# A change to a kernel

A Trainium2 kernel in raw Bass. Each change is traced through the code before it is run; then its result is given, and at the end why.

## The inputs

From the reference program:

~~~python
kernel_name = 'mk_gnn_preln_d4_gnn_r16_704b61'
~~~

The reference program's inputs, by name, type and shape:

~~~text
x: float32 [512, 512]
src: int32 [16384]
dst: int32 [16384]
edge_type_2: int32 [16384]
edge_weight: float32 [16384]
node_vec1: float32 [512, 1]
L0_gnn_W_gcn: float32 [2, 512, 512]
L0_gnn_b_gcn: float32 [2, 512]
L0_gnn_W_mlp: float32 [2, 512, 512]
L0_gnn_b_mlp: float32 [2, 512]
L1_gnn_f_w1: float32 [64, 16]
L1_gnn_f_b1: float32 [16]
L1_gnn_f_w2: float32 [16, 16]
L1_gnn_f_b2: float32 [16]
L1_gnn_s1_w: float32 [4, 16, 512]
L1_gnn_s1_b: float32 [4, 512]
L1_gnn_b1_w: float32 [4, 16, 512]
L1_gnn_b1_b: float32 [4, 512]
L1_gnn_wq: float32 [4, 512, 512]
L1_gnn_bq: float32 [4, 512]
L1_gnn_wk: float32 [4, 512, 512]
L1_gnn_bk: float32 [4, 512]
L1_gnn_wv: float32 [4, 512, 512]
L1_gnn_bv: float32 [4, 512]
L1_gnn_wo: float32 [4, 512, 512]
L1_gnn_bo: float32 [4, 512]
L1_gnn_s2_w: float32 [4, 16, 512]
L1_gnn_s2_b: float32 [4, 512]
L1_gnn_b2_w: float32 [4, 16, 512]
L1_gnn_b2_b: float32 [4, 512]
L1_gnn_m_w1: float32 [4, 512, 512]
L1_gnn_m_b1: float32 [4, 512]
L1_gnn_m_w2: float32 [4, 512, 512]
L1_gnn_m_b2: float32 [4, 512]
L2_gnn_W: float32 [512, 512]
L2_gnn_b: float32 [512]
L2_gnn_diffusion_weights: float32 [4]
L3_gnn_basis1: float32 [30, 512, 512]
L3_gnn_att1: float32 [2, 30]
L3_gnn_gate_w1: float32 [2, 512, 1]
L3_gnn_root1: float32 [512, 512]
L3_gnn_bias1: float32 [512]
L3_gnn_basis2: float32 [30, 512, 512]
L3_gnn_att2: float32 [2, 30]
L3_gnn_gate_w2: float32 [2, 512, 1]
L3_gnn_root2: float32 [512, 512]
L3_gnn_bias2: float32 [512]
~~~

## The kernel

This version passes the check below. Parts that the changes do not touch are left out, as marked.

~~~python
from contextlib import ExitStack
import concourse.bass as bass
from concourse import mybir
ALU = mybir.AluOpType
ACT = mybir.ActivationFunctionType
AX = mybir.AxisListType
F32 = mybir.dt.float32
F32R = mybir.dt.float32r
I32 = mybir.dt.int32
I16 = mybir.dt.int16
U8 = mybir.dt.uint8
P = 128
NODES = 512
D = 512
NT = NODES // P
KT = D // P
# ... lines 17 to 21 left out
HEADS = 4
DH = D // HEADS
BLOCKS = 4
# ... lines 25 to 28 left out
BSLOTS = 3
STEPS = 3
RING = 7
EPS = 1e-5
SCALE = DH ** -0.5
NOEDGE = -1e30
MAGIC = 1.5 * 2 ** 23
TURN = 6.283185
class Tiles:
    def __init__(self, names, base, banks=RING):
        self.at = {n: j for j, n in enumerate(names)}
        self.base, self.n, self.banks = base, len(names), banks
        self.end = base + len(names)
# ... lines 42 to 62 stand in the diff
            return ctx.enter_context(nc.sbuf_tensor(name, shape, dt))
        def sem(name):
            return top.enter_context(nc.semaphore(name))
        pre = Tiles(["tab", "flag", "z1", "z2"], 0)
        mid = Tiles(["deg", "dinv"], pre.end)
        n0 = Tiles([(s, l, t) for l in range(2) for s in ("G", "U", "H") for t in range(4)], mid.end)
        cnt = Tiles([("C", j) for j in range(NT)], n0.end)
        order1 = l1_order()
        n1 = Tiles(order1, cnt.end)
        assert n1.n % RING == 0
        PER = n1.n
# ... lines 74 to 88 left out
        mask = sb("mask", [P, NT, NODES])
# ... lines 90 to 92 left out
        sel = sb("sel", [P, 7, P], F32R)
# ... lines 94 to 98 left out
        minus_loww = sb("minus_loww", [P, 1])
        half = sb("half", [P, NT])
        hasedge = sb("hasedge", [P, NT])
        rinv = sb("rinv", [P, NT])
        stats = sb("stats", [P, NT, 6])
        mv = sb("mv", [P, NT, 2])
# ... lines 105 to 113 stand in the diff
        gwh = sb("gwh", [P, 2, KT, 2], F32R)
        gwl = sb("gwl", [P, 2, KT, 2], F32R)
        ge = sb("ge", [P, 2 * NT])
        gate = sb("gate", [P, 2 * NT])
        att = sb("att", [P, 2, 2, BASES])
        bas = sb("bas", [P, BSLOTS, D])
        macc = sb("macc", [P, 2, D])
        wraw = [sb(f"wraw{s}", [P, KT, D]) for s in range(2)]
        wh = [sb(f"wh{s}", [P, KT, D], F32R) for s in range(3)]
        wl = [sb(f"wl{s}", [P, KT, D], F32R) for s in range(3)]
# ... lines 124 to 127 left out
        brow = sb("brow", [P, D], F32R, ctx=cg)
# ... lines 129 to 167 left out
        hb_h = [sb(f"hb_h{i}", [P, NT, D], F32R, ctx=ec) for i in range(2)]
        hb_l = [sb(f"hb_l{i}", [P, NT, D], F32R, ctx=ec) for i in range(2)]
        D2 = sb("D2", [P, NODES], ctx=ec)
        xn0 = mask
        slope = sb("slope", [P, 2, D], ctx=ec)
        hv = sb("hv", [P, 2, D], ctx=ec)
        dg = sb("dg", [P, 4, NT], ctx=ec)
        diag = sb("diag", [P, NT, P], ctx=ec)
        ec.close()
# ... lines 177 to 182 stand in the diff
        vm_l = sb("vm_l", [P, NT, D], F32R, ctx=c1)
        qk_h = sb("qk_h", [P, 2, NODES], F32R, ctx=c1)
        qk_l = sb("qk_l", [P, 2, NODES], F32R, ctx=c1)
        PT_h = sb("PT_h", [P, NT, NODES], F32R, ctx=c1)
        PT_l = sb("PT_l", [P, NT, NODES], F32R, ctx=c1)
        oT_h = sb("oT_h", [P, HEADS, NODES], F32R, ctx=c1)
        oT_l = sb("oT_l", [P, HEADS, NODES], F32R, ctx=c1)
# ... lines 190 to 197 left out
        y2 = sb("y2", [P, NT, D], ctx=c2)
# ... lines 199 to 213 left out
        y3 = sb("y3", [P, NT, D], ctx=c3y)
# ... lines 215 to 218 left out
        c3.close()
        ring = top.enter_context(nc.psum_tensor("ring", [P, RING, 512], F32))
        edge_ps = [[ring[:, 4 - 3 * (m % 2) + j, :] for j in range(3)] for m in range(NT)]
        const_ready = sem("const_ready")
        const_step = sem("const_step")
# ... lines 224 to 229 stand in the diff
        hi_ready = sem("hi_ready")
        table_ready = sem("table_ready")
        whi_ready = sem("whi_ready")
        flags_ready = sem("flags_ready")
        dst_ready = sem("dst_ready")
# ... lines 235 to 257 left out
        ln_mv = sem("ln_mv")
        ln_var = sem("ln_var")
        ln_rstd = sem("ln_rstd")
        ln_xn = sem("ln_xn")
# ... lines 262 to 272 left out
        brow_ready = sem("brow_ready")
        exp_ready = sem("exp_ready")
        rden_ready = sem("rden_ready")
        probs_ready = sem("probs_ready")
# ... lines 277 to 284 left out
        def rows(ap):
            return ap.rearrange("(t p) n -> p t n", p=P)
        W1 = 4
# ... lines 288 to 314 left out
        def _(sp):
# ... lines 316 to 352 left out
            def bases(c, g):
                l, k = (c // KT, c % KT) if isinstance(c, int) else (1, c - KT)
                for s in range(BSLOTS):
                    sp.wait_ge(basis_used, c * BASES + (g * BSLOTS + (s + 1)))
                    src = l3["basis"][l][bass.ds(g * BSLOTS + s, 1), bass.ds(k * P, P), :]
# ... lines 358 to 364 left out
            for c in range(KT):
# ... lines 366 to 369 left out
                if c == 1:
                    sp.wait_ge(pass_act, 2 * NT)
                    sp.wait_ge(pass_dve, NT)
                    for r in range(2):
                        sp.dma_start(ct_d[r], CT[r][:]).then_inc(ct_stored, 16)
# ... lines 375 to 378 left out
            def block_loads(i, nxt, last):
# ... lines 380 to 383 left out
                if not last:
                    sp.wait_ge(brow_ready, i + 1)
                    load_biases(nxt)
                with sp.Fori(EARLY // 2, EARLY) as g:
                    bases(c, g)
                load_cond(nxt, 1, i * 2 + 3)
                with sp.Fori(EARLY, GROUPS) as g:
                    bases(c, g)
                if not last:
# ... lines 393 to 401 stand in the diff
            for t in range(NT):
                sp.wait_ge(tile_taken, n3.base + n3.at[("R", 1, t)] + 1)
                sp.dma_start(out_d[t * P:(t + 1) * P, :], x[:, t, :]).then_inc(out_stored, 16)
            sp.wait_ge(out_stored, 16 * NT)
        @block.gpsimd
        def _(pool):
            g = nc.gpsimd
            for clear in (bias_raw, fw2, cb, craw, braw, ones, half, zero_l, minus_low, minus_loww, ident, quarter):
                v = clear[:].bitcast(F32) if clear is zero_l else clear[:]
                last = g.memset(v, 1.0 if clear is ones else -0.5 if clear is half else 0.0)
            last.then_inc(const_step, 1)
# ... lines 413 to 415 left out
            g.affine_select(out=craw[:, 0, :], in_=craw[:, 0, :], compare_op=ALU.not_equal, fill=1.0, base=-98,
                            pattern=[[0, D]], channel_multiplier=1).then_inc(cond_clear, 1)
# ... lines 418 to 439 left out
            def low_weight(w, s, r):
                pool.wait_ge(weight_hi, w + 1)
                g.tensor_tensor(wl[s][:], wraw[r][:], wh[s][:].bitcast(F32), ALU.subtract).then_inc(weight_lo, 1)
            def inverse_root(n, t):
                pool.wait_ge(ln_var, n + 1)
                g.tensor_tensor(rstd[:, t:t + 1], ve[:, t:t + 1], half[:, 0:1], ALU.pow).then_inc(ln_rstd, 1)
            for w in range(2):
                low_weight(w, slot(w), w % 2)
            for t in range(NT):
                inverse_root(t, t)
            pool.wait_ge(deg_step, 1)
            g.tensor_tensor(dg[:, 2, :], dg[:, 1, :], half[:], ALU.pow).then_inc(deg_pool, 1)
            for w in range(2, W1 + 2):
# ... lines 453 to 473 stand in the diff
        def _(act):
            a = nc.scalar
            def high_weight(w, s, r, half_w, freed, following):
                if following is not None:
                    if not (isinstance(w, int) and w == 0):
# ... lines 479 to 481 left out
                if freed is not None:
                    act.wait_ge(tile_ready, freed)
                a.activation(wh[s][:], wraw[r][:], ACT.Copy).then_inc(weight_hi, 1)
# ... lines 485 to 489 left out
            def bank(T, name):
                return ring[:, T.bank(name), :]
            def high(T, base, name, out, func=ACT.Copy, **kw):
                act.wait_ge(tile_ready, base + (T.at[name] + 1))
                src = bank(T, name)
                if len(out.shape) == 3:
                    src = src.rearrange("p (a b) -> p a b", a=out.shape[1])
                a.activation(out, src, func, **kw).then_inc(hi_ready, 1)
            act.dma_start(wraw[0][:], weight_source(0)).then_inc(weight_loaded[0], 16)
            act.wait_ge(emb_step, 4)
            a.activation(rnd[:], noise[:], ACT.Sin, scale=TURN).then_inc(emb_act, 1)
            act.wait_ge(tile_ready, pre.base + pre.at["tab"] + 1)
            a.activation(whiT[:], ring[:, pre.bank("tab"), 3 * P:4 * P], ACT.Copy).then_inc(whi_ready, 1)
# ... lines 503 to 507 left out
            for m in range(NT):
                bits = act.value_load(turn_bits[0:1, m:m + 1], min_val=0, max_val=2 ** TURNS - 1)
                with act.Fori(0, TURNS) as q:
                    with act.If(((bits >> q) & 1) > 0):
                        for u in range(BODY):
# ... lines 513 to 515 left out
                            for r in range(1, scaled_by_act(u)):
                                last = a.activation(ohd[:, s, r, :], ohd[:, s, 0, :].bitcast(F32), ACT.Copy,
                                                    scale=scales[r][:, e])
# ... lines 519 to 530 left out
            for l in range(2):
# ... lines 532 to 538 left out
                for t in range(NT):
                    act.wait_ge(tile_ready, n0.base + n0.at[("H", l, t)] + 1)
                    if t >= 2 or l:
                        act.wait_ge(leaky_ready, 4 * l + t - 1)
                    a.activation(slope[:, t % 2, :], bank(n0, ("H", l, t)), ACT.Copy, scale=0.01).then_inc(slope_ready, 1)
# ... lines 544 to 549 left out
            def block_highs(i, last):
                b = i * PER + n1.base
                def hi(name, out, func=ACT.Copy):
                    high(n1, b, name, out, func)
                def hwi(j, freed):
                    if last:
                        hw(W1 + 6 * i + j)
                    else:
                        high_weight(i * 6 + (W1 + j), j % 3, j % 2, i * 3 + (W1 // 2 + j // 2), freed,
                                    block_weight(i + (j + 1) // 6, (j + 1) % 6))
# ... lines 560 to 592 stand in the diff
                hwi(7, after(("M", KT - 1)))
            with act.Fori(0, BLOCKS - 1) as i:
                block_highs(i, False)
            block_highs(BLOCKS - 1, True)
            hw(W3 + 1)
            for t in range(NT):
                high(n2, n2.base, ("T", t), y2T_h[:, :, t * P:(t + 1) * P])
# ... lines 600 to 611 left out
            for l in range(2):
                act.wait_ge(tile_ready, n3.base + n3.at[("g", l)] + 1)
                a.activation(ge[:], ring[:, n3.bank(("g", l)), 0:2 * NT], ACT.Exp, scale=-1.0).then_inc(gate_exp, 1)
                act.wait_ge(gate_step, l + 1)
                for r in range(2):
                    for t in range(NT):
                        high(n3, n3.base, ("Z", l, r, t), Z_h[:, r, t, :], ACT.Identity,
                             scale=gate[:, 2 * t + r:2 * t + r + 1])
# ... lines 620 to 626 left out
        def _(dve):
# ... lines 628 to 630 left out
            def bank(T, name):
                return ring[:, T.bank(name), :]
            def ready(T, base, name):
                dve.wait_ge(tile_ready, base + (T.at[name] + 1))
            def taken(T, base, name):
                dve.wait_ge(tile_taken, base + (T.at[name] + 1))
            def low(T, base, name, hi_count, out, hi, func=None, scalar=None):
                dve.wait_ge(hi_ready, hi_count + 1)
                src = bank(T, name)
                if len(out.shape) == 3:
                    src = src.rearrange("p (a b) -> p a b", a=out.shape[1])
# ... lines 642 to 646 left out
            def hold():
                v.memset(pace[:, holds[0]:holds[0] + 1], 0.0)
                holds[0] += 1
            def norm_stats(src, t, n):
                v.bn_stats(stats[:, t, :], src).then_inc(ln_stats, 1)
                dve.wait_ge(ln_stats, n + 1)
                hold()
                v.bn_aggr(mv[:, t, :], stats[:, t, :]).then_inc(ln_mv, 1)
                dve.wait_ge(ln_mv, n + 1)
                v.tensor_scalar(ve[:, t:t + 1], mv[:, t, 1:2], EPS, None, ALU.add).then_inc(ln_var, 1)
            def normalise(out, src, t, n):
                dve.wait_ge(ln_rstd, n + 1)
                v.tensor_scalar(out, src, mv[:, t, 0:1], rstd[:, t:t + 1], ALU.subtract, ALU.mult).then_inc(ln_xn, 1)
# ... lines 660 to 732 left out
            def clear_mix(c):
                if not (isinstance(c, int) and c == 0):
                    dve.wait_ge(mix_stored, c * 16)
                v.memset(macc[:], 0.0).then_inc(mix_clear, 1)
# ... lines 737 to 781 left out
            def mix_some(count):
                for c, g, s in mixes[:count]:
                    if g == s == 0:
                        clear_mix(c)
                    mix_at(c, g, s)
                del mixes[:count]
# ... lines 788 to 836 left out
            for j in range(NT):
# ... lines 838 to 844 left out
                v.tensor_tensor(ctmp[2][:], C, Csum[:, j, :], ALU.add).then_inc(tile_taken, 1)
# ... lines 846 to 863 left out
            for k in range(STEPS):
                v.tensor_scalar(rdw[:, k, :], rinv[:], dw[:, k + 1:k + 2], None, ALU.mult).then_inc(l2_step, 1)
            for t in range(NT):
                norm_stats(x[:, t, :], t, NT + t)
            for t in range(NT):
                normalise(xl[:, t, :], x[:, t, :], t, NT + t)
                dve.wait_ge(ln_xn, NT + t + 1)
# ... lines 871 to 894 stand in the diff
                def value(t):
                    lo(("v", t), vm_l[:, t, :], vm_h[:, t, :])
# ... lines 897 to 973 stand in the diff
                    lo(("M", m), vm_l[:, m, :], vm_h[:, m, :], func=ALU.max, scalar=0.0)
                    mix_some(1)
                split_cond(1, i * 2 + 3)
# ... lines 977 to 991 stand in the diff
                c = slice(t * P, (t + 1) * P)
                low(n2, n2.base, ("T", t), hi2[("T", t)], y2T_l[:, :, c], y2T_h[:, :, c])
            base = STEPS + NT + 1
            for t in range(NT):
                dve.wait_ge(hi_ready, hi2[("A", 0, t)] + 1)
                v.tensor_scalar(acc2[:, t, :], bank(n2, ("A", 0, t)), dw[:, 0:1], None, ALU.mult).then_inc(l2_step, 1)
                low(n2, n2.base, ("A", 0, t), hi2[("A", 0, t)], cur_l[:, 0, t, :], cur_h[:, 0, t, :])
            for k in range(1, STEPS + 1):
                for t in range(NT):
# ... lines 1001 to 1006 left out
                    ins = v.scalar_tensor_tensor(acc2[:, t, :], bank(n2, name), rdw[:, k - 1, t:t + 1], acc2[:, t, :], ALU.mult, ALU.add)
                    if k < STEPS:
                        ins.then_inc(l2_step, 1)
                        low(n2, n2.base, name, hi2[name], cur_l[:, k % 2, t, :], cur_h[:, k % 2, t, :], func=ALU.mult,
                            scalar=rinv[:, t:t + 1])
                    else:
                        ins.then_inc(tile_taken, 1)
            for t in range(NT):
                taken(n2, n2.base, ("A", STEPS, t))
                v.scalar_tensor_tensor(x[:, t, :], acc2[:, t, :], 0.0, x[:, t, :], ALU.max, ALU.add).then_inc(l2_step, 1)
# ... lines 1017 to 1026 stand in the diff
                low(n3, n3.base, ("T", t), hi3[("T", t)], hT_l[0][:, :, c], hT_h[0][:, :, c])
            for r in range(2):
                dve.wait_ge(c_hi, r + 1)
                v.tensor_tensor(C_l[:, r, :, :], Cr[r][:], f(C_h[:, r, :, :]), ALU.subtract).then_inc(c_ready, 1)
            for l in range(2):
                dve.wait_ge(gate_exp, l + 1)
                v.tensor_scalar(gate[:], ge[:], 1.0, None, ALU.add).then_inc(tile_taken, 1)
                taken(n3, n3.base, ("g", l))
                v.reciprocal(gate[:], gate[:]).then_inc(gate_step, 1)
# ... lines 1036 to 1041 left out
                for t in range(NT):
# ... lines 1043 to 1045 left out
                    else:
                        ready(n3, n3.base, name)
                        v.tensor_tensor(x[:, t, :], x[:, t, :], bank(n3, name), ALU.add).then_inc(tile_taken, 1)
        @block.tensor
        def _(pe):
            te = nc.tensor
            def begin(T, base, name):
                j = T.at[name]
                if j >= RING or not isinstance(base, int):
                    pe.wait_ge(tile_taken, base + (j - RING + 1))
                elif j == 0:
                    pe.wait_ge(tile_taken, base)
                return ring[:, T.bank(name), :]
            def taken(T, base, name):
                pe.wait_ge(tile_taken, base + (T.at[name] + 1))
            def multiply(out, pairs):
                for n, (l, r) in enumerate(pairs):
                    last = te.matmul(out, l, r, start=n == 0, stop=n == len(pairs) - 1)
                return last
            def three(lh, ll, rh, rl):
                return [(lh, rh), (lh, rl), (ll, rh)]
            def cols(ap, k, m):
                return ap[:, k, m * P:(m + 1) * P]
            def bias_to_rows(j, rows_ap):
                return (sel[:, j, :], rows_ap[:])
            def bias_to_columns(j, rows_ap, m):
                return (rows_ap[:, m * P:(m + 1) * P], sel[:, j:j + 1, :].broadcast_to([P, NT, P]))
            def transposes(out, ins):
                for n, ap in enumerate(ins):
                    last = te.transpose(out[:, n * P:(n + 1) * P], ap, ident[:])
                return last
# ... lines 1077 to 1127 left out
            for j in range(NT):
                last = te.matmul(out[:, j * P:(j + 1) * P], ones[:], diag[:, j, :], start=True, stop=True)
# ... lines 1130 to 1133 left out
            for l in range(2):
                B = n0.base
# ... lines 1136 to 1153 left out
                for t in range(NT):
                    out = begin(n0, B, ("H", l, t))
                    multiply(out, [bias_to_rows(2 * l + 1, bias_rows)]
                             + [p for k in range(KT) for p in three(cols(uh, k, t), cols(ul, k, t), wh[s][:, k, :], wl[s][:, k, :])]
                             ).then_inc(tile_ready, 1)
            for j in range(NT):
                out = begin(cnt, cnt.base, ("C", j))
                transposes(out, [cols(Csum, m, j) for m in range(NT)]).then_inc(tile_ready, 1)
            pe.wait_ge(tile_taken, n1.base)
            pe.wait_ge(emb_step, 9)
            with pe.Fori(0, BLOCKS) as i:
                b = i * PER + n1.base
                def weight(j):
                    pe.wait_ge(weight_lo, i * 6 + (W1 + j + 1))
                    return wh[j % 3], wl[j % 3]
                def done(name):
                    taken(n1, b, name)
                def tile(name, pairs):
                    multiply(begin(n1, b, name), pairs).then_inc(tile_ready, 1)
                def condition(s, t):
                    n = "ab".index(s)
                    if t == 0:
                        pe.wait_ge(cond_ready, i * 2 + (n + 1))
                    tile(("S" + s, t), [(stk[:, t * P:(t + 1) * P], cond[:, 2 * n, :])])
                    tile(("B" + s, t), [(stk[:, t * P:(t + 1) * P], cond[:, 2 * n + 1, :])])
                def transpose_rows(s, t):
# ... lines 1180 to 1185 stand in the diff
                def columns_product(name, m, w, rh, rl, bias):
                    tile((name, m), [bias_to_columns(bias, brow, m)] + [p for k in range(KT) for p in
# ... lines 1188 to 1242 stand in the diff
                transposes(begin(n2, B, ("T", t)), [cols(y2, t, k) for k in range(KT)]).then_inc(tile_ready, 1)
            pe.wait_ge(weight_lo, W2 + 1)
            s = slot(W2)
            for t in range(NT):
                taken(n2, B, ("T", t))
                multiply(begin(n2, B, ("A", 0, t)), [bias_to_rows(4, bias_rows)] + [p for k in range(KT) for p in
                         three(cols(y2T_h, k, t), cols(y2T_l, k, t), wh[s][:, k, :], wl[s][:, k, :])]).then_inc(tile_ready, 1)
            pe.wait_ge(l2_step, STEPS + NT + 1)
            for k in range(1, STEPS + 1):
                c = (k - 1) % 2
                taken(n2, B, ("A", k - 1, NT - 1))
                for t in range(NT):
                    multiply(begin(n2, B, ("A", k, t)), [p for m in range(NT) for p in
                             ((cols(adj_r, m, t), cur_h[:, c, m, :]), (cols(adj_r, m, t), cur_l[:, c, m, :]))]).then_inc(tile_ready, 1)
            B = n3.base
            for t in range(NT):
                pe.wait_ge(y_ready, NT + t + 1)
                transposes(begin(n3, B, ("T", t)), [cols(y3, t, k) for k in range(KT)]).then_inc(tile_ready, 1)
            for l in range(2):
# ... lines 1262 to 1264 left out
                for t in range(NT):
                    last = multiply(out[:, 2 * t:2 * t + 2], [p for k in range(KT) for p in
                                    three(cols(h, k, t), cols(hl, k, t), gwh[:, l, k, :], gwl[:, l, k, :])])
                last.then_inc(tile_ready, 1)
# ... lines 1269 to 1279 left out
                for m in range(NT):
                    if l == 0:
                        pairs = [bias_to_columns(5, bias_rows, m)]
# ... lines 1283 to 1285 left out
                    else:
                        pairs = [bias_to_rows(6, bias_rows)]
# ... lines 1288 to 1290 left out
                    multiply(begin(n3, B, ("R", l, m)), pairs).then_inc(tile_ready, 1)
# ... lines 1292 to 1301 left out
def kernel(**inputs):
    import numpy as _np
    import concourse.bacc as _bacc
    from concourse import mybir as _mybir
    from concourse.bass_utils import run_bass_kernel_spmd as _run
    nc = _bacc.Bacc("TRN2", target_bir_lowering=False, num_devices=1)
    arrays, d = {}, {}
    for name in _INS:
        a = _np.ascontiguousarray(inputs[name])
        arrays[f"in_{name}"] = a
        d[name] = nc.dram_tensor(f"in_{name}", a.shape, _mybir.dt.from_np(a.dtype), kind="ExternalInput").ap()
# ... lines 1313 to 1322 stand in the diff
~~~

## The check

Each version is built for the chip and then run in the instruction-level simulator with its race detector on. The run must end, and the outputs must be finite and agree with the reference within bounds. A version can fail by a data race, a semaphore race, a deadlock, NaN or inf, wrong values, a read of memory that it has not written, or a refusal by the build. The simulator fills memory that was never written with NaN and refuses most reads of bytes that still belong to an earlier tile.

## Change 1, to the kernel above

~~~diff
--- before.py
+++ after.py
@@ -42,21 +42,21 @@
     def bank(self, name):
         return self.at[name] % self.banks
 def l1_order():
-    o = []
     ln = lambda s, t: [("S" + s, t), ("B" + s, t)]
-    o += ln("a", 0) + ln("a", 1) + [("Ta", 0)] + ln("a", 2) + [("v", 0), ("Ta", 1)] + ln("a", 3)
-    o += [("v", 1), ("Ta", 2), ("v", 2), ("Ta", 3), ("v", 3)]
-    for h in range(HEADS):
-        o += [("q", h), ("k", h)]
-        if h:
-            o += [("PT", h - 1, m) for m in range(NT)] + [("PV", h - 1)]
-        o += [("s", h, j) for j in range(NT)]
-    o += [("PT", HEADS - 1, m) for m in range(NT)] + [("PV", HEADS - 1)]
-    o += [("o", 0)] + ln("b", 0) + [("o", 1)] + ln("b", 1) + [("Tb", 0), ("o", 2)] + ln("b", 2)
+    scores = lambda h: [("s", h, j) for j in range(NT)]
+    PT = lambda h: [("PT", h, m) for m in range(NT)]
+    o = ln("a", 0) + ln("a", 1) + [("Ta", 0)] + ln("a", 2) + [("Ta", 1), ("v", 0)] + ln("a", 3)
+    o += [("Ta", 2), ("v", 1), ("Ta", 3)]
+    o += [("q", 0), ("k", 0), ("v", 2)] + scores(0) + [("q", 1), ("k", 1), ("v", 3)] + scores(1)
+    for h in range(2, HEADS):
+        o += PT(h - 2) + [("q", h), ("k", h), ("PV", h - 2)] + scores(h)
+    for h in range(HEADS - 2, HEADS):
+        o += PT(h) + [("PV", h)]
+    o += [("o", 0), ("o", 1)] + ln("b", 0) + ln("b", 1) + [("Tb", 0), ("o", 2)] + ln("b", 2)
     o += [("Tb", 1), ("o", 3)] + ln("b", 3) + [("Tb", 2), ("Tb", 3)]
     o += [("M", m) for m in range(KT)] + [("X", t) for t in range(NT)]
     return o
-def program(nc, x_d, src_d, dst_d, type_d, w_d, noise_d, l0, l1, l2, l3, out_d, mix_d, ct_d):
+def program(nc, x_d, src_d, dst_d, type_d, w_d, noise_d, l0, l1, l2, l3, out_d, mix_d, ct_d, x_s):
     top = ExitStack()
     with top:
         def sb(name, shape, dt=F32, ctx=top):
@@ -105,9 +105,9 @@
         ve = sb("ve", [P, NT])
         rstd = sb("rstd", [P, NT])
         pace = sb("pace", [P, 64])
-        nmin = sb("nmin", [P, NT])
-        rsum = sb("rsum", [P, NT])
-        rden = sb("rden", [P, NT])
+        nmin = sb("nmin", [P, 2, NT])
+        rsum = sb("rsum", [P, 2, NT])
+        rden = sb("rden", [P, 2, NT])
         dw = sb("dw", [P, STEPS + 1])
         rdw = sb("rdw", [P, STEPS, NT])
         gw = sb("gw", [P, 2, KT, 2])
@@ -177,6 +177,7 @@
         c1 = ExitStack()
         xl = sb("xl", [P, NT, D], ctx=c1)
         yp = sb("yp", [P, NT, D], ctx=c1)
+        probs_of = [yp, x]
         yT_h = sb("yT_h", [P, KT, NODES], F32R, ctx=c1)
         yT_l = sb("yT_l", [P, KT, NODES], F32R, ctx=c1)
         vm_h = sb("vm_h", [P, NT, D], F32R, ctx=c1)
@@ -224,6 +225,7 @@
         sel_step = sem("sel_step")
         small_loaded = sem("small_loaded")
         x_loaded = sem("x_loaded")
+        x_stored = sem("x_stored")
         edges_loaded = sem("edges_loaded")
         tile_ready = sem("tile_ready")
         tile_taken = sem("tile_taken")
@@ -393,9 +395,13 @@
                     bases(c + 1, 0)
                 store_mix(c)
             load_biases(0)
+            sp.wait_ge(tile_taken, n0.end)
+            sp.dma_start(rows(x_s), x[:]).then_inc(x_stored, 16)
             with sp.Fori(0, BLOCKS - 1) as i:
                 block_loads(i, i + 1, False)
             block_loads(BLOCKS - 1, BLOCKS - 1, True)
+            sp.wait_ge(tile_taken, n1.base + (BLOCKS - 1) * PER + n1.at[("PT", HEADS - 1, NT - 1)] + 1)
+            sp.dma_start(x[:], rows(x_s)).then_inc(x_loaded, 16)
             sp.wait_ge(tile_taken, n2.base)
             for r in range(2):
                 sp.dma_start(Cr[r][:], ct_d[r]).then_inc(ct_loaded, 16)
@@ -453,21 +459,24 @@
                 low_weight(w, slot(w), w % 2)
             for t in range(NT):
                 inverse_root(NT + t, t)
+            for t in range(NT):
+                inverse_root(2 * NT + t, t)
             with pool.Fori(0, BLOCKS) as i:
-                for t in range(NT):
-                    inverse_root(i * 8 + (8 + t), t)
                 for j in (2, 3, 4):
                     low_weight(i * 6 + (W1 + j), j % 3, j % 2)
                 for t in range(NT):
                     inverse_root(i * 8 + (12 + t), t)
-                for j in (5, 6, 7):
+                for j in (5, 6):
                     low_weight(i * 6 + (W1 + j), j % 3, j % 2)
+                for t in range(NT):
+                    inverse_root(i * 8 + (16 + t), t)
+                low_weight(i * 6 + (W1 + 7), 7 % 3, 7 % 2)
             low_weight(W3 + 1, slot(W3 + 1), (W3 + 1) % 2)
             for t in range(NT):
-                inverse_root(40 + t, t)
+                inverse_root(44 + t, t)
             low_weight(W3 + 2, slot(W3 + 2), (W3 + 2) % 2)
             for t in range(NT):
-                inverse_root(44 + t, t)
+                inverse_root(48 + t, t)
             for w in range(W3 + 3, W3 + 6):
                 low_weight(w, slot(w), w % 2)
         @block.scalar
@@ -560,33 +569,53 @@
                 def after(name):
                     return b + (n1.at[name] + 1)
                 def exps(h):
+                    pr = probs_of[h % 2]
                     for j in range(NT):
                         act.wait_ge(tile_taken, after(("s", h, j)))
-                        a.activation(yp[:, j, :], yp[:, j, :], ACT.Exp, bias=nmin[:, j:j + 1], scale=-1.0,
-                                     accum_out=rsum[:, j:j + 1]).then_inc(exp_ready, 1)
-                def attend(h):
+                        a.activation(pr[:, j, :], pr[:, j, :], ACT.Exp, bias=nmin[:, h % 2, j:j + 1], scale=-1.0,
+                                     accum_out=rsum[:, h % 2, j:j + 1]).then_inc(exp_ready, 1)
+                def norm_rows(s, t):
+                    hi(("T" + s, t), yT_h[:, :, t * P:(t + 1) * P])
+                def value(t):
+                    hi(("v", t), vm_h[:, t, :])
+                def query_key(h):
+                    hi(("q", h), qk_h[:, 0, :])
+                    hi(("k", h), qk_h[:, 1, :])
+                def probs_T(h):
                     for m in range(NT):
                         hi(("PT", h, m), PT_h[:, m, :])
+                def mean_value(h):
                     hi(("PV", h), oT_h[:, h, :])
                 hwi(2, b)
-                for t in range(NT):
-                    if t:
-                        hi(("v", t - 1), vm_h[:, t - 1, :])
-                    hi(("Ta", t), yT_h[:, :, t * P:(t + 1) * P])
-                hi(("v", NT - 1), vm_h[:, NT - 1, :])
-                for h in range(HEADS):
-                    hi(("q", h), qk_h[:, 0, :])
-                    hi(("k", h), qk_h[:, 1, :])
-                    if h == 0:
-                        hwi(3, after(("v", NT - 1)))
-                    if h:
-                        attend(h - 1)
-                    exps(h)
+                norm_rows("a", 0)
+                norm_rows("a", 1)
+                value(0)
+                norm_rows("a", 2)
+                value(1)
+                norm_rows("a", 3)
+                query_key(0)
+                value(2)
+                exps(0)
+                query_key(1)
+                value(3)
+                exps(1)
+                probs_T(0)
+                hwi(3, after(("v", NT - 1)))
+                query_key(2)
+                mean_value(0)
+                exps(2)
+                probs_T(1)
+                query_key(3)
+                mean_value(1)
+                exps(3)
+                probs_T(2)
+                mean_value(2)
                 hwi(4, after(("q", HEADS - 1)))
-                attend(HEADS - 1)
+                probs_T(3)
+                mean_value(3)
                 hwi(5, after(("k", HEADS - 1)))
                 for t in range(NT):
-                    hi(("Tb", t), yT_h[:, :, t * P:(t + 1) * P])
+                    norm_rows("b", t)
                 hwi(6, after(("o", NT - 1)))
                 for m in range(KT):
                     hi(("M", m), vm_h[:, m, :], ACT.Relu)
@@ -871,24 +900,27 @@
                 v.tensor_scalar(xl[:, t, :], xl[:, t, :], 0.0, None, ALU.max).then_inc(xl_ready, 1)
             dve.wait_ge(xl_ready, NT)
             dve.wait_ge(ct_stored, 32)
+            for t in range(NT):
+                norm_stats(xl[:, t, :], t, 2 * NT + t)
             with dve.Fori(0, BLOCKS) as i:
                 b = i * PER + n1.base
                 hb = i * PERH + HI1
                 def lo(name, out, hi, **kw):
                     low(n1, b, name, hb + hi1[name], out, hi, **kw)
-                def stats_of(s, t):
-                    if s == "a":
-                        dve.wait_ge(tile_taken, b + (n1.at[("X", t)] + 1 - PER))
-                    norm_stats(xl[:, t, :], t, i * 8 + (8 + 4 * "ab".index(s) + t))
+                def stats_of(n, name, t):
+                    taken(n1, b, (name, t))
+                    norm_stats(xl[:, t, :], t, n)
                 def conditioned(s, t):
                     n = i * 8 + (8 + 4 * "ab".index(s) + t)
-                    normalise(yp[:, t, :], xl[:, t, :], t, n)
-                    dve.wait_ge(ln_xn, n + 1)
+                    dve.wait_ge(ln_mv, n + 1)
                     ready(n1, b, ("S" + s, t))
-                    v.tensor_tensor(yp[:, t, :], yp[:, t, :], bank(n1, ("S" + s, t)), ALU.mult).then_inc(tile_taken, 1)
+                    v.scalar_tensor_tensor(yp[:, t, :], xl[:, t, :], mv[:, t, 0:1], bank(n1, ("S" + s, t)), ALU.subtract,
+                                           ALU.mult).then_inc(tile_taken, 1)
+                    dve.wait_ge(ln_rstd, n + 1)
                     taken(n1, b, ("S" + s, t))
                     ready(n1, b, ("B" + s, t))
-                    v.tensor_tensor(yp[:, t, :], yp[:, t, :], bank(n1, ("B" + s, t)), ALU.add).then_inc(tile_taken, 1)
+                    v.scalar_tensor_tensor(yp[:, t, :], yp[:, t, :], rstd[:, t:t + 1], bank(n1, ("B" + s, t)), ALU.mult,
+                                           ALU.add).then_inc(tile_taken, 1)
                 def transposed(s, t):
                     c = slice(t * P, (t + 1) * P)
                     lo(("T" + s, t), yT_l[:, :, c], yT_h[:, :, c])
@@ -897,77 +929,98 @@
                 def residual(name, t):
                     ready(n1, b, (name, t))
                     v.tensor_tensor(xl[:, t, :], xl[:, t, :], bank(n1, (name, t)), ALU.add).then_inc(tile_taken, 1)
-                def masked(h, j):
-                    ready(n1, b, ("s", h, j))
-                    hold()
-                    v.tensor_tensor_reduce(out=yp[:, j, :], in0=bank(n1, ("s", h, j)), in1=mask[:, j, :], scale=-SCALE,
-                                           scalar=3e38, op0=ALU.add, op1=ALU.min,
-                                           accum_out=nmin[:, j:j + 1]).then_inc(tile_taken, 1)
-                def probs(h, j):
-                    n = i * 16 + (4 * h + j + 1)
-                    dve.wait_ge(exp_ready, n)
-                    v.reciprocal(rden[:, j:j + 1], rsum[:, j:j + 1]).then_inc(rden_ready, 1)
-                    dve.wait_ge(rden_ready, n)
-                    v.tensor_scalar(yp[:, j, :], yp[:, j, :], rden[:, j:j + 1], hasedge[:, j:j + 1], ALU.mult,
-                                    ALU.mult).then_inc(probs_ready, 1)
-                def attend(h):
+                def masked(h):
+                    if h == 1:
+                        dve.wait_ge(x_stored, 16)
+                    for j in range(NT):
+                        ready(n1, b, ("s", h, j))
+                        hold()
+                        v.tensor_tensor_reduce(out=probs_of[h % 2][:, j, :], in0=bank(n1, ("s", h, j)), in1=mask[:, j, :],
+                                               scale=-SCALE, scalar=3e38, op0=ALU.add, op1=ALU.min,
+                                               accum_out=nmin[:, h % 2, j:j + 1]).then_inc(tile_taken, 1)
+                def probs(h, tiles):
+                    pr = probs_of[h % 2]
+                    for j in tiles:
+                        n = i * 16 + (4 * h + j + 1)
+                        dve.wait_ge(exp_ready, n)
+                        v.reciprocal(rden[:, h % 2, j:j + 1], rsum[:, h % 2, j:j + 1]).then_inc(rden_ready, 1)
+                        dve.wait_ge(rden_ready, n)
+                        v.tensor_scalar(pr[:, j, :], pr[:, j, :], rden[:, h % 2, j:j + 1], hasedge[:, j:j + 1], ALU.mult,
+                                        ALU.mult).then_inc(probs_ready, 1)
+                def query(h):
+                    lo(("q", h), qk_l[:, 0, :], qk_h[:, 0, :])
+                    mix_some(1)
+                def key(h):
+                    lo(("k", h), qk_l[:, 1, :], qk_h[:, 1, :])
+                    mix_some(1)
+                def probs_T(h):
                     for m in range(NT):
                         lo(("PT", h, m), PT_l[:, m, :], PT_h[:, m, :])
+                def mean_value(h):
                     lo(("PV", h), oT_l[:, h, :], oT_h[:, h, :])
                 order = [(g, s) for g in range(BASES // BSLOTS) for s in range(BSLOTS)]
                 def mix_some(count):
                     for g, s in order[:count]:
                         mix_at(i + KT, g, s)
                     del order[:count]
-                clear_mix(i + KT)
-                stats_of("a", 0)
-                stats_of("a", 1)
                 conditioned("a", 0)
-                stats_of("a", 2)
                 conditioned("a", 1)
                 transposed("a", 0)
-                stats_of("a", 3)
-                conditioned("a", 2)
                 dve.wait_ge(braw_loaded, i * 96 + 96)
                 v.tensor_copy(brow[:], braw[:]).then_inc(brow_hi, 1)
                 dve.wait_ge(brow_hi, i + 1)
                 v.scalar_tensor_tensor(brow[:], f(brow[:]), minus_odd[:], braw[:], ALU.mult, ALU.add).then_inc(brow_ready, 1)
+                conditioned("a", 2)
+                transposed("a", 1)
                 value(0)
-                transposed("a", 1)
                 conditioned("a", 3)
+                transposed("a", 2)
                 value(1)
-                mix_some(1)
-                transposed("a", 2)
+                transposed("a", 3)
+                clear_mix(i + KT)
+                query(0)
+                key(0)
                 value(2)
-                mix_some(1)
-                transposed("a", 3)
+                mix_some(2)
+                masked(0)
+                query(1)
+                probs(0, (0, 1))
+                key(1)
+                probs(0, (2, 3))
                 value(3)
                 mix_some(2)
-                for h in range(HEADS):
-                    lo(("q", h), qk_l[:, 0, :], qk_h[:, 0, :])
+                masked(1)
+                mix_some(2)
+                for h in range(2, HEADS):
+                    probs_T(h - 2)
+                    query(h)
+                    probs(h - 1, (0, 1))
+                    key(h)
+                    probs(h - 1, (2, 3))
+                    mean_value(h - 2)
                     mix_some(1)
-                    if h:
-                        probs(h - 1, NT - 1)
-                    lo(("k", h), qk_l[:, 1, :], qk_h[:, 1, :])
+                    masked(h)
                     mix_some(2)
-                    if h:
-                        attend(h - 1)
-                        mix_some(2)
-                    masked(h, 0)
-                    for j in range(1, NT):
-                        masked(h, j)
-                        probs(h, j - 1)
-                probs(HEADS - 1, NT - 1)
-                attend(HEADS - 1)
+                probs_T(HEADS - 2)
+                probs(HEADS - 1, range(NT))
+                mean_value(HEADS - 2)
+                mix_some(2)
+                probs_T(HEADS - 1)
+                mean_value(HEADS - 1)
                 mix_some(2)
                 assert len(order) == (BASES // BSLOTS - EARLY) * BSLOTS
-                for t in range(NT):
+                nb = i * 8 + 12
+                for t in range(2):
                     residual("o", t)
-                    taken(n1, b, ("o", t))
-                    stats_of("b", t)
+                    stats_of(nb + t, "o", t)
+                conditioned("b", 0)
+                conditioned("b", 1)
+                transposed("b", 0)
+                for t in range(2, NT):
+                    residual("o", t)
+                    stats_of(nb + t, "o", t)
                     conditioned("b", t)
-                    if t:
-                        transposed("b", t - 1)
+                    transposed("b", t - 1)
                 transposed("b", NT - 1)
                 split_cond(0, i * 2 + 2)
                 for m in range(KT):
@@ -977,15 +1030,18 @@
                 mix_some(2)
                 for t in range(NT):
                     residual("X", t)
+                    stats_of(i * 8 + (16 + t), "X", t)
             dve.wait_ge(tile_taken, n2.base)
+            dve.wait_ge(x_loaded, 32)
             for t in range(NT):
                 v.tensor_tensor(x[:, t, :], x[:, t, :], xl[:, t, :], ALU.add).then_inc(l2_step, 1)
+            dve.wait_ge(ln_rstd, 44)
             for t in range(NT):
                 dve.wait_ge(l2_step, STEPS + t + 1)
-                norm_stats(x[:, t, :], t, 40 + t)
-            for t in range(NT):
-                normalise(y2[:, t, :], x[:, t, :], t, 40 + t)
-                dve.wait_ge(ln_xn, 40 + t + 1)
+                norm_stats(x[:, t, :], t, 44 + t)
+            for t in range(NT):
+                normalise(y2[:, t, :], x[:, t, :], t, 44 + t)
+                dve.wait_ge(ln_xn, 2 * NT + t + 1)
                 v.tensor_scalar(y2[:, t, :], y2[:, t, :], 0.0, None, ALU.max).then_inc(y_ready, 1)
             v.tensor_copy(adj_r[:], adj[:]).then_inc(l2_step, 1)
             for t in range(NT):
@@ -1017,10 +1073,10 @@
             base += 4 * STEPS
             for t in range(NT):
                 dve.wait_ge(l2_step, base + t + 1)
-                norm_stats(x[:, t, :], t, 44 + t)
-            for t in range(NT):
-                normalise(y3[:, t, :], x[:, t, :], t, 44 + t)
-                dve.wait_ge(ln_xn, 44 + t + 1)
+                norm_stats(x[:, t, :], t, 48 + t)
+            for t in range(NT):
+                normalise(y3[:, t, :], x[:, t, :], t, 48 + t)
+                dve.wait_ge(ln_xn, 3 * NT + t + 1)
                 v.tensor_scalar(y3[:, t, :], y3[:, t, :], 0.0, None, ALU.max).then_inc(y_ready, 1)
             for t in range(NT):
                 c = slice(t * P, (t + 1) * P)
@@ -1180,6 +1236,10 @@
                     done(("B" + s, t))
                     out = begin(n1, b, ("T" + s, t))
                     transposes(out, [cols(yp, t, k) for k in range(KT)]).then_inc(tile_ready, 1)
+                def part(out, pairs, first=False, last=False):
+                    for n, (l, r) in enumerate(pairs):
+                        ins = te.matmul(out, l, r, start=first and n == 0, stop=last and n == len(pairs) - 1)
+                    return ins
                 def rows_product(name, t, lh, ll, w, bias):
                     tile((name, t), [bias_to_rows(bias, brow)] + [p for k in range(KT) for p in
                          three(cols(lh, k, t), cols(ll, k, t), w[0][:, k, :], w[1][:, k, :])])
@@ -1188,55 +1248,112 @@
                          three(cols(w[0], k, m), cols(w[1], k, m), rh[:, k, :], rl[:, k, :])])
                 def value(t, w):
                     done(("Ta", t))
-                    rows_product("v", t, yT_h, yT_l, w, 0)
-                def attend(h):
-                    pe.wait_ge(probs_ready, i * 16 + (4 * h + 4))
+                    out = begin(n1, b, ("v", t))
+                    part(out, [p for k in range(KT) for p in three(cols(yT_h, k, t), cols(yT_l, k, t), w[0][:, k, :], w[1][:, k, :])],
+                         first=True)
+                    if t == 0:
+                        pe.wait_ge(brow_ready, i + 1)
+                    part(out, [bias_to_rows(0, brow)], last=True).then_inc(tile_ready, 1)
+                def query_key(h):
+                    columns_product("q", h, wq, yT_h, yT_l, 1)
+                    if h == 0:
+                        weight(2)
+                    columns_product("k", h, wk, yT_h, yT_l, 2)
+                def scores(h):
+                    done(("k", h))
+                    for j in range(NT):
+                        tile(("s", h, j), three(qk_h[:, 0, j * P:(j + 1) * P], qk_l[:, 0, j * P:(j + 1) * P], qk_h[:, 1, :], qk_l[:, 1, :]))
+                def probs_T(h):
                     for m in range(NT):
+                        if m == 0:
+                            pe.wait_ge(probs_ready, i * 16 + (4 * h + 4))
                         out = begin(n1, b, ("PT", h, m))
-                        transposes(out, [cols(yp, j, m) for j in range(NT)]).then_inc(tile_ready, 1)
-                    done(("PT", h, NT - 1))
-                    tile(("PV", h), [p for m in range(NT) for p in
-                                     three(cols(vm_h, m, h), cols(vm_l, m, h), PT_h[:, m, :], PT_l[:, m, :])])
+                        transposes(out, [cols(probs_of[h % 2], j, m) for j in range(NT)]).then_inc(tile_ready, 1)
+                def mean_value(h):
+                    out = begin(n1, b, ("PV", h))
+                    for m in range(NT):
+                        done(("PT", h, m))
+                        last = part(out, three(cols(vm_h, m, h), cols(vm_l, m, h), PT_h[:, m, :], PT_l[:, m, :]),
+                                    first=m == 0, last=m == NT - 1)
+                    last.then_inc(tile_ready, 1)
+                def hidden(m, half, w):
+                    out = begin(n1, b, ("M", m)) if half == 0 else bank_of(("M", m))
+                    c = slice(half * NODES // 2, (half + 1) * NODES // 2)
+                    pairs = [(brow[:, m * P:(m + 1) * P], sel[:, 4:5, :].broadcast_to([P, NT // 2, P]))]
+                    pairs += [p for k in range(KT) for p in three(cols(w[0], k, m), cols(w[1], k, m), yT_h[:, k, c], yT_l[:, k, c])]
+                    ins = part(out[:, c], pairs, first=True, last=True)
+                    if half:
+                        ins.then_inc(tile_ready, 1)
+                def bank_of(name):
+                    return ring[:, n1.bank(name), :]
                 condition("a", 0)
                 condition("a", 1)
                 transpose_rows("a", 0)
                 condition("a", 2)
+                transpose_rows("a", 1)
                 w = weight(0)
-                pe.wait_ge(brow_ready, i + 1)
                 value(0, w)
-                transpose_rows("a", 1)
                 condition("a", 3)
+                transpose_rows("a", 2)
                 value(1, w)
-                transpose_rows("a", 2)
+                transpose_rows("a", 3)
+                done(("Ta", NT - 1))
+                wq, wk = weight(1), (wh[2], wl[2])
+                query_key(0)
                 value(2, w)
-                transpose_rows("a", 3)
+                scores(0)
+                query_key(1)
                 value(3, w)
-                wq, wk = weight(1), weight(2)
-                for h in range(HEADS):
-                    columns_product("q", h, wq, yT_h, yT_l, 1)
-                    columns_product("k", h, wk, yT_h, yT_l, 2)
-                    if h:
-                        attend(h - 1)
-                    done(("k", h))
-                    for j in range(NT):
-                        tile(("s", h, j), three(qk_h[:, 0, j * P:(j + 1) * P], qk_l[:, 0, j * P:(j + 1) * P], qk_h[:, 1, :], qk_l[:, 1, :]))
-                attend(HEADS - 1)
+                scores(1)
+                for h in range(2, HEADS):
+                    probs_T(h - 2)
+                    query_key(h)
+                    mean_value(h - 2)
+                    scores(h)
+                probs_T(HEADS - 2)
+                mean_value(HEADS - 2)
                 w = weight(3)
+                head = lambda t, h: three(cols(oT_h, h, t), cols(oT_l, h, t), w[0][:, h, :], w[1][:, h, :])
+                early = {}
+                for t in range(2):
+                    early[t] = begin(n1, b, ("o", t))
+                    part(early[t], [bias_to_rows(3, brow)] + head(t, 0) + head(t, 1), first=True)
+                done(("PV", HEADS - 2))
+                for t in range(2):
+                    part(early[t], head(t, 2))
+                probs_T(HEADS - 1)
+                mean_value(HEADS - 1)
                 done(("PV", HEADS - 1))
-                for t in range(NT):
+                for t in range(2):
+                    part(early[t], head(t, 3), last=True).then_inc(tile_ready, 1)
+                condition("b", 0)
+                condition("b", 1)
+                transpose_rows("b", 0)
+                for t in range(2, NT):
                     rows_product("o", t, oT_h, oT_l, w, 3)
                     condition("b", t)
-                    if t:
-                        transpose_rows("b", t - 1)
-                transpose_rows("b", NT - 1)
+                    if t == 2:
+                        transpose_rows("b", 1)
                 w = weight(4)
+                done(("Tb", 1))
+                hidden(0, 0, w)
+                hidden(1, 0, w)
+                transpose_rows("b", 2)
+                hidden(2, 0, w)
+                transpose_rows("b", 3)
+                hidden(3, 0, w)
                 done(("Tb", NT - 1))
                 for m in range(KT):
-                    columns_product("M", m, w, yT_h, yT_l, 4)
+                    hidden(m, 1, w)
                 w = weight(5)
-                done(("M", KT - 1))
                 for t in range(NT):
-                    rows_product("X", t, vm_h, vm_l, w, 5)
+                    out = begin(n1, b, ("X", t))
+                    part(out, [bias_to_rows(5, brow)], first=True)
+                    for k in range(KT):
+                        if t == 0:
+                            done(("M", k))
+                        last = part(out, three(cols(vm_h, k, t), cols(vm_l, k, t), w[0][:, k, :], w[1][:, k, :]), last=k == KT - 1)
+                    last.then_inc(tile_ready, 1)
             B = n2.base
             for t in range(NT):
                 pe.wait_ge(y_ready, t + 1)
@@ -1313,10 +1430,11 @@
     out = nc.dram_tensor("out", (NODES, D), _mybir.dt.float32, kind="ExternalOutput").ap()
     mix_d = nc.dram_tensor("mix_scratch", (2, 2, P, KT * D), _mybir.dt.float32).ap()
     ct_d = nc.dram_tensor("count_scratch", (2, P, NT, NODES), _mybir.dt.int16).ap()
+    x_s = nc.dram_tensor("row_scratch", (NODES, D), _mybir.dt.float32).ap()
     l0 = {n: d[f"L0_gnn_{n}"] for n in _L0}
     l1 = {n: d[f"L1_gnn_{n}"] for n in _L1}
     l2 = {"W": d["L2_gnn_W"], "b": d["L2_gnn_b"], "dw": d["L2_gnn_diffusion_weights"]}
     l3 = {n: [d[f"L3_gnn_{n}{l}"] for l in (1, 2)] for n in ("basis", "att", "gate_w", "root", "bias")}
-    program(nc, d["x"], d["src"], d["dst"], d["edge_type_2"], d["edge_weight"], d["node_vec1"], l0, l1, l2, l3, out, mix_d, ct_d)
+    program(nc, d["x"], d["src"], d["dst"], d["edge_type_2"], d["edge_weight"], d["node_vec1"], l0, l1, l2, l3, out, mix_d, ct_d, x_s)
     r = _run(nc, [arrays], core_ids=[0])
     return r.results[0]["out"]
~~~

### Trace

1. The diff, in its order.
   - `l1_order`: new tile order per block.
   - `program`: takes `x_s`.
   - `nmin`, `rsum`, `rden`: become `[P, 2, NT]`.
   - `probs_of = [yp, x]`: odd heads use `x`.
   - `x_stored`: new semaphore.
   - SP: stores `x` to `x_s` after `n0.end`, reloads it after the last `PT`.
   - Pool: LayerNorm indices shift by 4, `inverse_root` moves past the X tiles, low weight 7 last.
   - ACT: new order of `hi`, `exps`, `hwi`.
   - DVE: statistics of `xl` before the loop and after each X, `conditioned` fused, two heads in flight, `o` 0 and 1 first.
   - PE: split groups for `v`, `PV`, `o`, `M`, `X`.
   - Host: `row_scratch`.

2. Tile numbering. Sa0..Ba1 0-3, Ta0 4, Sa2/Ba2 5-6, Ta1 7, v0 8, Sa3/Ba3 9-10, Ta2 11, v1 12, Ta3 13, q0 14, k0 15, v2 16, s0 17-20, q1 21, k1 22, v3 23, s1 24-27, PT0 28-31, q2 32, k2 33, PV0 34, s2 35-38, PT1 39-42, q3 43, k3 44, PV1 45, s3 46-49, PT2 50-53, PV2 54, PT3 55-58, PV3 59, o0 60, o1 61, b-tiles 62-65, Tb0 66, o2 67, 68-69, Tb1 70, o3 71, 72-73, Tb2 74, Tb3 75, M 76-79, X 80-83. That is 84 = 12 × 7, so the ring assertion holds.

3. Does DVE take in that order? a0, a1, Ta0, a2, Ta1, v0, a3, Ta2, v1, Ta3, q0, k0, v2, s0, q1, k1, v3, s1; then PT(h-2), q, k, PV(h-2), s for 2 and 3; PT2, PV2, PT3, PV3; o0, o1, b0, b1, Tb0; t=2 gives 67-70, t=3 gives 71-74; Tb3, M, X. Every position agrees. ACT's highs run Ta0, Ta1, v0, Ta2, v1, Ta3, q0, k0, v2, q1, k1, v3, PT0, q2, k2, PV0 and onward in order. `hi1` is built in unseen lines; the number of highs is unchanged.

4. PE opens o0 and o1 before PT3. `begin` for 60 waits for tile 53 taken, for 61 tile 54 (PV2, already issued). Banks are 4 and 5; PT3 and PV3 use 6, 0, 1, 2, 3. Could another `start` clear the open sums? The Trainium skill's PSUM page confines the clearing to the written bank, so these survive. `tile_ready` for o0 fires after PV3, so the count stays in order. Head 2 is guarded by `done(("PV", HEADS - 2))`, head 3 by `done(("PV", HEADS - 1))`.

5. `hidden` opens M0 (waits 69) and M1 (waits 70) before Tb2, M2 (waits 71) after Tb2, M3 (waits 72) after Tb3. Banks 6, 0, 1, 2 against Tb2 4 and Tb3 5: disjoint. The second half's `start` clears bits of the bank whose first half is complete; only bits are cleared, data stays. Half 0 reads node columns 0-255 after `done(("Tb", 1))`; ACT and DVE then write 256-511. The bias operand is `[P, 2, 128]` against 256 output columns, which matches. Only half 1 increments `tile_ready`.

6. Deadlock around two heads. ACT `exps(0)` needs s0 taken; DVE reaches `masked(0)` after v2, whose high precedes `exps(0)`. DVE `query(1)` needs the q1 high, after `exps(0)`. PE v3 waits only for tile 16. PE `probs_T(0)` needs 4 `probs_ready`, supplied before `value(3)`. For h=3, PE `probs_T(1)` needs 8, given by `probs(h - 1, ...)` in the h=2 trip. PT2 needs 12, from the h=3 trip; PT3 needs 16, from `probs(HEADS - 1, range(NT))`, which needs `exps(3)`, before ACT's `probs_T(2)`. No cycle.

7. Weights. Slot 0 is refilled after v3 (`hwi(3, ...)`), slot 1 after q3, slot 2 after k3, slot 0 after o3, slot 1 after M3: each after its last reader. Pool lowers 2, 3, 4, then b roots, 5, 6, X roots, 7. PE needs 4 for M and 5 for X; the b roots need o tiles and weight 3. X roots need weight 5, already lowered; PE first wants weight 7 at q0 of the next block. No loop appears in the printed part; the prefetch waits inside `high_weight` are left out.

8. LayerNorm counts. Pre-loop 8-11; b gives i·8+12+t; X gives i·8+16+t. In block 0 a reads 8-11, in block 1 16-19, which X of block 0 produced; a middle trip i=2 reads 24-27, produced as 8+16. Last X is 40-43, then 44 and 48. Pool has the same numbers. `ln_xn` stood at 8 before the blocks and is not incremented in them, so 9-12 and 13-16 are right. Can `ve` be overwritten before Pool reads it? Each `conditioned` waits for `ln_rstd`, and the last set is closed by `dve.wait_ge(ln_rstd, 44)`.

9. `conditioned` computes (x-mean)·S, then ·rstd + B, algebraically the old result. Each instruction has one PSUM input. `mv` is guarded by `ln_mv`, `yp` by `taken(S)`. The residual result is guarded by `taken(n1, b, (name, t))` before `bn_stats`.

10. `x` as score buffer. The first overwrite is `masked(1)` behind `dve.wait_ge(x_stored, 16)`. `masked(3)` follows PT1 taken, and next block's `masked(1)` follows PT3 taken. `masked(2)` writes `yp` after PT0 taken; `conditioned("b", 0)` after PT2. The reload waits for the last block's PT3 tile 3 taken, hence after PE's final read; the store is ordered before it through DVE's own wait. DVE then waits `x_loaded` 32. The initial load's increment is unseen: 32 is right if it was one DMA of 16. Whether the last x addition of layer 0 carries `tile_taken` rather than `leaky_ready` is also unseen; the latter name fits the leaky result held in `hv`.

11. `nmin`, `rsum`, `rden` are reused two heads later. `rsum[h % 2]` is rewritten after s(h) taken, which DVE reaches after the reciprocal of h-2 whose `rden_ready` it awaited. PT_h is overwritten only after PT(h+1) is ready, issued behind PV(h). qk likewise: q(h+1) is issued behind the scores of h.

12. Mixes after `clear_mix`: 4 by v2, 6 by key(1), 8, 10, 15, 20, 22, 24. The old count was 4+12+6+2 = 24, so the assertion on what remains agrees. `brow` is rewritten after the previous X3 was taken; v waits `brow_ready` before the bias row. Printed `hold` calls go from 40 to 44, within 64 columns. The declared sizes of `nmin`, `rsum` and `rden` grow by 48 bytes a partition; the total cannot be formed.

13. Weighing. No fault is found in order, banks, counts or buffers. The riskiest new access is the reuse of `x`, closed by `x_stored` before `masked(1)` and by the PT3 wait with `x_loaded` 32 at the end; its residual doubt is the two unseen lines of step 10, which would give a race. The forecast is that the version passes.

Verdict before the run: it passes the check (chance of passing: 82 in 100).

### Result

The version passed the check.

## Why change 1 passed

A near version failed with a data race:

~~~text
RaceCondition: Single-core race (core 0)
WRITE(ve) without proper synchronization with prior op READ(ve) which is Pool instruction #117, but this WRITE is only synchronized with Pool instructions through #115.
Prior Instruction I-869 :  PL TensorTensor wait:S[ln_var]>=R[Pool_tmp_866] out=[dt.float32@rstd_set:[[4, 128], [1, 1]]] in=[dt.float32@ve_set:[[4, 128], [1, 1]], dt.float32@half_set:[[4, 128], [1, 1]]] op=AluOpType.pow  update:S[ln_rstd]++1
[cut]
~~~

From that version to this one:

~~~diff
--- before.py
+++ after.py
@@ -1036,4 +1036,5 @@
             for t in range(NT):
                 v.tensor_tensor(x[:, t, :], x[:, t, :], xl[:, t, :], ALU.add).then_inc(l2_step, 1)
+            dve.wait_ge(ln_rstd, 44)
             for t in range(NT):
                 dve.wait_ge(l2_step, STEPS + t + 1)
~~~

The easy break was `ve` at the loop's exit. The change adds `stats_of(i * 8 + (16 + t), "X", t)` after each X residual; Pool reads that `ve` column in `inverse_root(i * 8 + (16 + t), t)`. Within a trip, and into the next block, `dve.wait_ge(ln_rstd, n + 1)` in `conditioned` holds DVE back before the column is rewritten. After the last block no `conditioned` follows: statistics 40 to 43 have no reader on DVE, and `norm_stats(x[:, t, :], t, 44 + t)` writes the same columns. The waits on `tile_taken`, `x_loaded` and `l2_step` do not cover those Pool reads. `dve.wait_ge(ln_rstd, 44)` does, since 44 increments are indices 0 to 43.

The near version lacks only that line. Its message names a write of `ve` against Pool instruction #117, a pow reading `ve`, with synchronization only through #115. The Pool wait on a register value fits a root inside `pool.Fori`. The DVE write is not printed, but the single added wait stands after the loop and removes the fault, so the write is a `norm_stats` after it; the roots up to index 39 were already awaited in `conditioned`, so the read is an X root of the last block. The rule, from the message, is that a write must be synchronized with the earlier read on another engine. The old kernel had no X statistics; its last in-loop ones were consumed by `normalise`, which waits on `ln_rstd`.

On a chip. No chip run of this version is shown, and a pass in the simulator leaves that open.

The trace in hindsight. The forecast was right. Step 8 decided it: it asked whether `ve` can be overwritten before Pool reads it and closed that with `dve.wait_ge(ln_rstd, 44)`. One count in step 12 is wrong: the printed `hold` calls go from 36 to 40, and 40 to 44 is reached only by adding four for the first layer's statistics, whose calls are in left-out lines. The pass is not touched by it. Recounted: 84 tiles, banks 4 and 5 for the early o sums, last X indices 40 to 43, 24 mixes, 48 declared bytes. Step 13 ranked the reuse of `x` as riskiest, while the near version shows `ve` at the loop's exit was at least as exposed. Steps 3, 7 and 10 leaned on left-out lines (`hi1`, the prefetch waits, the first `x` load and the last layer-0 addition); the pass settles these for the simulator.

To carry over. When a producer is moved to the end of a loop body so that its consumer falls in the next trip, check the last trip separately: find which wait orders the other engine's final reads before the code after the loop rewrites the buffer.
